# A change to a kernel

A Trainium2 kernel in raw Bass. Each change is traced through the code before it is run; then its result is given, and at the end why.

## The inputs

The reference program's inputs, by name, type and shape:

~~~text
x: float32 [8, 64, 224, 224]
L0_conv_W_id: float32 [64, 64, 3, 3]
L0_conv_b_id: float32 [64]
L0_conv_W_dl: float32 [64, 64]
L0_conv_b_dl: float32 [64]
L0_conv_W_al: float32 [64, 64]
L0_conv_b_al: float32 [64]
L0_conv_W1_low: float32 [4, 64]
L0_conv_W2_low: float32 [64, 4]
L0_conv_W_dh: float32 [192, 192]
L0_conv_b_dh: float32 [192]
L0_conv_W_ah: float32 [192, 192]
L0_conv_b_ah: float32 [192]
L0_conv_W1_high: float32 [12, 192]
L0_conv_W2_high: float32 [192, 12]
L0_conv_W_enc: float32 [64, 256, 3, 3]
L0_conv_b_enc: float32 [64]
~~~

## The kernel

This version passes the check below. Parts that the changes do not touch are left out, as marked.

~~~python
from collections import namedtuple
from contextlib import ExitStack
import numpy as np
import concourse.bass as bass
from concourse import mybir
ALU = mybir.AluOpType
ACT = mybir.ActivationFunctionType
AX = mybir.AxisListType
F32 = mybir.dt.float32
F16 = mybir.dt.float16
B, C, H, W = 8, 64, 224, 224
HW = H * W
G = 32
P = 128
HALF = H // 2
EPS = 1e-5
TAPS = 9
WP = W + 2
R = 8
NB = HALF // R
RH = R + 2
NT = 2 * W
XS = 3
NREC = HALF // 2
# ... lines 25 to 28 left out
LB = B - 1
# ... lines 30 to 32 left out
ER = 8
NE = H // ER
EH = ER + 2
CH = 4
NTILE = W // 4
NI = 6
NODES = [0.0, 0.75, -0.75, 1.5, -1.5]
STEP = 0.75
VW = NI * NTILE
MN = CH * NTILE
EN = ER * W // 2
D_EVEN_AT = 6952
SMALL_AT = 14136
KEPT = HALF - 7 * (1 + 2 + 4)
CG = 8
NGR = C // CG
HR = HALF
# ... lines 50 to 55 stand in the diff
          -0.8037387518059161, 0.49761866763201545, 0.02963552764599851, -0.07576571478927333]
MX = [0, 0, 6, 0, 0, 1, 1, 4, 5, 1, 3, 0, 0, 0, 3, 2]
MY = [0, 1, 0, 5, 2, 0, 2, 0, 0, 6, 0, 4, 6, 3, 5, 2]
NK = len(MX)
NF = 7
SUM_L = float(np.sum(DEC_LO) ** 3)
SUM_H = float(np.sum(DEC_LO) ** 2 * np.sum(DEC_HI))
NG = 2 * NF
# ... lines 64 to 68 left out
def input_transform():
    at = np.array([[p ** k for p in NODES] + [1.0 if k == 3 else 0.0] for k in range(4)])
# ... lines 71 to 77 left out
def constants():
# ... lines 79 to 92 left out
    fw = np.zeros((H, 2, NI, NTILE))
    bt = input_transform()
    for t in range(NTILE):
        for j in range(NI):
# ... lines 97 to 105 stand in the diff
    for p in range(P):
        for k, q in enumerate((p ^ 1, p ^ C, p ^ 1 ^ C)):
# ... lines 108 to 116 left out
    inside = np.zeros((6, 3, 2, NTILE), np.float16)
    for ky in range(3):
        for kind in range(3):
            if 0 <= ky - 1 + (0, 1, H - 1)[kind] < H:
                inside[3 + ky, kind, 0, 0] = 1.0
                inside[3 + ky, kind, 1, NTILE - 1] = 1.0
            else:
                inside[ky, kind] = -1.0
# ... lines 125 to 131 stand in the diff
        "ident": np.concatenate([np.eye(C), np.eye(C)], axis=0).astype(f),
        "pick": pick.astype(f),
        "dsum": dsum.astype(f),
        "inside": inside.reshape(6, 3 * 2 * NTILE),
# ... lines 136 to 142 stand in the diff
        def sem(stack, name):
            return stack.enter_context(nc.semaphore(name))
        ps = top.enter_context(nc.psum_tensor("ps", [P, 8, 512], F32))
        psum = [ps[:, i, :] for i in range(8)]
        partner = sb(top, "partner", [P, 3, P])
        mv_all = sb(top, "mv_all", [P, LB, 2])
        norm_all = sb(top, "norm_all", [P, B, 2])
        w_max = sb(top, "w_max", [P, 1])
        b_id = sb(top, "b_id", [P, 1])
        big = sb(top, "big", [P, 2 * ROWS])
        early, e_map = big[:, 0:2 * SX], big[:, 2 * SX:2 * ROWS]
        rows = [big[0:HALF, k * ROWS:k * ROWS + ROWS].rearrange("w (r s c) -> w r s c", r=HR, s=2) for k in range(2)]
        pool_of = sb(top, "pool_of", [P, C * W])
        e_max = sb(top, "e_max", [P, 4])
        einv = sb(top, "einv", [P, 1])
# ... lines 158 to 160 left out
        rows_out = [sem(top, f"rows_out{k}") for k in range(2)]
        step_in = [sem(top, f"step_in{k}") for k in range(2)]
        with ExitStack() as mid:
            images, ahead = main(nc, x, t, out, ps, psum, sb, sem, top, pool_of, early, e_map, partner, mv_all, norm_all, w_max, unit)
            shared = [sb(mid, f"shared{k}", [P, NI * 3 * C]) for k in range(2)]
            weff = [m[:, :].bitcast(F16).rearrange("p (s i y e) -> p s i y e", s=2, i=NI, y=3) for m in shared]
            late = 2 * SX + 4608
            u32 = big[:, late:late + 2 * NI * 3 * C].rearrange("p (s i y e) -> p s i y e", s=2, i=NI, y=3)
            late += 2 * NI * 3 * C
            b32, bn = [big[:, late + 4 * C * k:late + 4 * C * (k + 1)] for k in range(2)]
            late += 8 * C
            even = big[:, late:late + 4 * C].rearrange("p (k y e) -> p k y e", k=2, y=2)
            b16 = big[:, late:late + 2 * C].bitcast(F16)
            assert late + 4 * C <= ROWS
            xg = [pool_of[0:HALF, GS * g:GS * g + GS].rearrange("h (a c w) -> h a c w", a=2, c=CG) for g in range(NGR)]
            at = [0]
            def carve(lanes, n, dt, pattern, **sizes):
# ... lines 178 to 193 stand in the diff
            assert spot == D_EVEN_AT - 4 * MN and 3 * GS <= spot <= 4 * GS - 7 * C
            ab = carve(P, 4 * MN, F32, "p (k a n) -> p k a n", k=2, a=2)
            d_even = carve(P, 2 * EH * VW, F16, "p (b r s n) -> p b r s n", b=2, r=EH, s=2)
            bw = carve(P, 2 * C, F16, "p (i e) -> p i e", i=4)
            records7 = carve(P, NREC * 6, F32, "p (n k) -> p n k", k=6)
            assert at[0] <= SMALL_AT
            spare = [m[:, TAPS * C:2 * TAPS * C] for m in shared]
# ... lines 201 to 210 left out
            def spread_max(pe):
                pe.wait_ge(emax_part, 5)
                pe.matmul(psum[7][:, 0:P], emx[:, 5:6].broadcast_to((P, P)), partner[:, 0, :], start=True, stop=True).then_inc(emax_all, 1)
            link = Link(cleared, einv_ready, b32_in, act_rows, dve_rows, first_split, emx, emax_part, emax_all, spread_max, sx, stat_in, unit)
            with ExitStack() as pre:
# ... lines 216 to 219 left out
                placed = {"wa_high": spare[1][0:96, 0:6 * C].rearrange("p (g n) -> p g n", g=2),
                          "w2_high": spare[1][0:12, 6 * C:9 * C],
# ... lines 222 to 231 stand in the diff
                    first.sync(sp)
                    maps.sync(sp)
# ... lines 234 to 250 left out
                def _(pool):
                    first.gpsimd(pool)
                    maps.gpsimd(pool)
                    images.gpsimd(pool)
# ... lines 255 to 271 stand in the diff
        fh = sb(s1, "fh", [HALF, 2, NS1])
        records = sb(s1, "records", [HALF, C, 2, 6])
        w32 = shared[0][:, 0:TAPS * C].rearrange("p (t e) -> p t e", t=TAPS)
        wmx = sb(s1, "wmx", [P, 2])
        mhalf = sb(s1, "mhalf", [P, 1])
        lane_var = sb(s1, "lane_var", [P, 1])
# ... lines 278 to 283 stand in the diff
        z = sb(s1, "z", [12, 2])
        sg = sb(s1, "sg", [96, 3])
# ... lines 286 to 291 left out
        at = [2 * C]
# ... lines 293 to 307 left out
        group_in = [sem(top, f"group_in{i}") for i in range(NGR)]
        w_in = sem(top, "w_in")
# ... lines 310 to 315 stand in the diff
        wmax_part = sem(top, "wmax_part")
# ... lines 317 to 325 left out
        row_ready = sem(top, "row_ready")
        normal = sem(top, "normal")
        dch = sem(top, "dch")
        t_done = sem(top, "t_done")
        s_ready = sem(top, "s_ready")
# ... lines 331 to 338 left out
        rows_first = sem(top, "rows_first")
# ... lines 340 to 361 left out
        FIRST = 24
        after = {"mean": 3, "variance": 9, "project": 15, "weigh": 23, "squeeze": 29, "excite": 33, "bias": 39,
                 "weights0": 45, "weights1": 49, "weights2": 53, "weights3": 57}
        stage_at = {n: s for s, n in after.items()}
        small, low_bank = psum[7], psum[6]
        def sync(sp):
            def load(k):
                wc, g = k // NGR, k % NGR
# ... lines 370 to 373 left out
            def write(k):
                wc, hh = part(k)
                sp.wait_ge(act_rows, scalar_rows(C * k + C))
                sp.wait_ge(dve_rows, vector_rows(C * k + C))
# ... lines 378 to 387 stand in the diff
            for s in range(2):
                sp.dma_start(w32[C * s:C * s + C, :, :], t["w_id"]).then_inc(w_in, 16)
                sp.dma_start(b_id[C * s:C * s + C, :], t["b_id"]).then_inc(w_in, 16)
            sp.dma_start(partner[:, :, :], t["partner"]).then_inc(consts_in, 16)
            for n in names:
                sp.dma_start(c3[n][(slice(None),) * len(t[n].shape)], t[n]).then_inc(consts_in, 16)
            for k in range(NGR, 2 * NGR):
# ... lines 395 to 397 left out
                sp.wait_ge(product, C + CG * g + CG)
                sp.wait_ge(measured, g + 1)
# ... lines 400 to 416 stand in the diff
                                 x[1, :, s * HALF + k * CR // 2:s * HALF + (k + 1) * CR // 2, :].rearrange("c h w -> c (h w)"))                      .then_inc(stat_in[k], 16)
            sp.wait_ge(ends_set, 1)
            for k in range(2):
# ... lines 420 to 433 stand in the diff
                for j in js:
                    for wc in range(2):
                        mm = pe.matmul(low_bank[:, j * NG:j * NG + NG], u_sum[:, wc, 2 * j:2 * j + 2, :].rearrange("w u c -> w (u c)"),
                                       c3["gw"][:, wc, :], start=(wc == 0), stop=(wc == 1))
                return mm
            def mean():
# ... lines 440 to 442 left out
                pe.matmul(small[:, 0:C], ones[:, :], mv[:, :, 0], start=True, stop=True).then_inc(mean_done, 1)
            def variance():
                pe.wait_ge(dev_ready, 1)
                pe.matmul(small[:, C:2 * C], ones[:, :], dev[:, 0, :], start=True, stop=True).then_inc(var_done, 1)
# ... lines 447 to 451 left out
            def weigh():
                pe.wait_ge(s_ready, 1)
# ... lines 454 to 459 left out
                mm.then_inc(y_done, 1)
# ... lines 461 to 513 left out
            for k in range(4):
                wc, hh = part(k)
                first = 0 if hh == 0 else N0
                width = N0 if hh == 0 else NS1 - N0
                length = HR + NF if hh == 0 else HR
                for c in range(C):
# ... lines 520 to 522 left out
                    elif n == 2 or hh == 0 and c % CG == 0:
                        pe.wait_ge(group_in[g], 32 * wc + 32)
# ... lines 525 to 536 left out
                    far_out = last_rows(psum[bank][0:HALF, :], 0, length)
                    pe.matmul(far_out, xg[g][:, far, c % CG, :], last_rows(fh[:, far, :], first, length),
# ... lines 539 to 545 stand in the diff
        def scalar(act):
# ... lines 547 to 558 left out
            def bias():
# ... lines 560 to 564 left out
                for j, kx, v in ((0, 0, -1.0), (3, 2, -64 / 27)):
                    for n in range(2):
# ... lines 567 to 579 stand in the diff
                        bank, _ = place(n)
                        act.wait_ge(product, n + 1)
                        length = HR + NF if hh == 0 else HR
                        ps = psum[bank][0:HALF, 0:2 * length].rearrange("w (s r) -> w s r", s=2)
# ... lines 584 to 587 left out
                    if k == LAST:
                        if c + 1 == after["excite"]:
                            excite()
# ... lines 591 to 597 stand in the diff
                        if c in (48, 52):
                            split_hi((c - 48) // 4)
            act.wait_ge(b32_in, 32)
        def vector(dve):
            count = [0]
            def step(ins):
                count[0] += 1
                ins.then_inc(dch, 1)
                dve.wait_ge(dch, count[0])
            def spread(pairs):
                return pairs.unsqueeze(2).broadcast_to((P, G, 2))
            def measure(k, c):
                wc, g = k // NGR, k % NGR
                if c == 0:
                    dve.wait_ge(group_in[g], 32 * wc + 32)
# ... lines 613 to 617 left out
            def aggregate(c):
                if c % CG == 0:
                    dve.wait_ge(measured, NGR + c // CG + 1)
                dve.bn_aggr(mv[:, c, :], records[:, c, :, :].rearrange("p a b -> p (a b)")).then_inc(aggregated, 1)
            gm = gmean.rearrange("p g a -> p (g a)")
            def mean():
# ... lines 624 to 629 stand in the diff
                dve.tensor_tensor(dev[:, 0, :], dev[:, 0, :], mv[:, :, 1], ALU.add).then_inc(dev_ready, 1)
                step(dve.tensor_tensor_reduce(masked[:, 0, :], gm, c3["ident"][:, :], -1.0, 0.0, ALU.mult, ALU.add,
                                              neg_m[:, 0:1]))
            def variance():
# ... lines 634 to 636 left out
                dve.tensor_tensor_reduce(masked[:, 1, :], gvar.rearrange("p g a -> p (g a)"), c3["ident"][:, :],
                                         1.0, 0.0, ALU.mult, ALU.add, lane_var[:, 0:1]).then_inc(var_ready, 1)
            def second_project():
# ... lines 640 to 658 left out
                ins.then_inc(s_ready, 1)
# ... lines 660 to 665 left out
            def weigh():
                dve.wait_ge(y_done, 1)
                for g in range(3):
                    m = C if g == 0 else 96
                    step(dve.tensor_tensor_reduce(junk[0:m, g, :], low_bank[0:m, 200 + NK * g:200 + NK * g + NK],
                                                  c3["pick"][0:m, g, :], 1.0, 0.0, ALU.mult, ALU.add,
                                                  yd[0:m, g:g + 1]))
# ... lines 673 to 680 stand in the diff
                dve.tensor_scalar(z[0:12, 1:2], low_bank[0:12, 257:258], 0.0, None, ALU.max).then_inc(z_ready, 1)
            def excite():
                dve.memset(inside[:, :, :, :], 0.0).then_inc(ends_set, 1)
            def bias():
# ... lines 685 to 694 left out
            def weights(k, part):
                sw, n = k // 2, k % 2
# ... lines 697 to 701 left out
                def node(i, w, p):
                    step(dve.scalar_tensor_tensor(u32[:, sw, i, ys, :], g[:, :, 1, :], p, w, ALU.mult, ALU.add))
# ... lines 704 to 710 stand in the diff
                if part == 1:
                    step(dve.scalar_tensor_tensor(q, g[:, :, 2, :], far * far, u32[:, sw, 0, ys, :], ALU.mult, ALU.add))
# ... lines 713 to 725 left out
            step(dve.memset(yd[:, :], 0.0))
# ... lines 727 to 733 stand in the diff
                                      apply_absolute_value=True).then_inc(wmax_part, 1)
# ... lines 735 to 738 left out
                for c in range(C):
                    n = C * k + c
                    if by_vector(n):
                        bank, _ = place(n)
                        dve.wait_ge(product, n + 1)
                        length = HR + NF if hh == 0 else HR
                        ps = psum[bank][0:HALF, 0:2 * length].rearrange("w (s r) -> w s r", s=2)
# ... lines 746 to 770 left out
            dve.reciprocal(einv[:, :], emx[:, 6:7]).then_inc(einv_ready, 1)
        def gpsimd(pool):
            pool.wait_ge(wmax_part, 1)
            pool.partition_all_reduce(wmx[:, 1:2], wmx[:, 0:1], P, bass.bass_isa.ReduceOp.max).then_inc(wmax_all, 1)
# ... lines 775 to 790 stand in the diff
                pool.wait_ge(s_high, 2 + u)
                pool.tensor_tensor(s_hl[u][:, :, :, 1, :].rearrange("w h r e -> w (h r) e"),
                                   s_in[u].rearrange("w h r e -> w (h r) e"),
                                   s_hl[u][:, :, :, 0, :].rearrange("w h r e -> w (h r) e"), ALU.subtract).then_inc(first_split, 1)
# ... lines 795 to 801 stand in the diff
        CHR, CHN = CR // 2, 2 * NCH
# ... lines 803 to 807 left out
        bias_summed = sem(top, "bias_summed")
# ... lines 809 to 819 stand in the diff
        conv_done = sem(top, "conv_done")
# ... lines 821 to 831 left out
        FIRST = EH - 1
# ... lines 833 to 839 left out
        def fresh(step):
# ... lines 841 to 846 stand in the diff
        def rows_of(u):
            return CH - 1 if u == NU - 1 else CH
# ... lines 849 to 855 left out
        LATE = (ROWS - 2 * SX) // EN
# ... lines 857 to 868 stand in the diff
                if k >= 4:
                    sp.wait_ge(stat_used, k - 3)
                j, c = k // CHN, k % CHN
                for s in range(2):
                    sp.dma_start(sx[k % 4][C * s:C * s + C, :],
                                 x[j + 1, :, s * HALF + c * CHR:s * HALF + c * CHR + CHR, :].rearrange("c h w -> c (h w)"))\
# ... lines 875 to 882 stand in the diff
            sp.wait_ge(dve_rows, 3 * C // 2)
# ... lines 884 to 899 left out
        def tensor(pe):
            def gen(tile, lhs):
                k = tile if tile < FIRST else (tile - FIRST) % ER
                if tile in (0, 1, 1 + CH):
                    pe.wait_ge(first_split, 1 + (tile + CH - 1) // CH)
# ... lines 905 to 907 left out
                if k >= 3:
                    pe.wait_ge(lo_done, tile - 2)
                elif k == 2 and tile >= FIRST + ER:
# ... lines 911 to 929 stand in the diff
                o = o.rearrange("p (r t) -> p r t", t=NTILE)
                column = slice(0, 0) if i in (1, 2) else slice(NTILE - 1, NTILE) if v else slice(0, 1)
# ... lines 932 to 934 left out
                for n, (a, b, kind, cols) in enumerate(parts):
                    m = inside[:, kind:kind + 1, v, cols].broadcast_to((P, b - a, cols.stop - cols.start))
                    mm = pe.matmul(o[:, a:b, cols], bw[:, j, :], m, start=False, stop=(n == len(parts) - 1))
                return mm
            def conv(step, bank, pair):
                n = step % 2
                for place, i in enumerate(pair):
                    o = [psum[bank][C * s:C * s + C, MN * place:MN * place + MN] for s in range(2)]
                    pieces = [(a, b, sw, ky) for a, b in ((0, 0), (0, 1), (1, 0)) for sw in range(2) for ky in range(3)]
# ... lines 944 to 964 left out
            for step in range(NE):
                for k in range(fresh(step)):
                    if step == 0 and k == 4:
# ... lines 968 to 970 left out
                        mm.then_inc(bias_summed, 1)
# ... lines 972 to 975 left out
                pe.wait_ge(lo_done, FIRST + ER * step - (step == NE - 1))
# ... lines 977 to 986 left out
                if fresh(step):
                    pe.wait_ge(lo_done, tile_of(step, 6))
# ... lines 989 to 996 left out
            ahead.conv_rest(pe)
        def scalar(act):
# ... lines 999 to 1005 stand in the diff
                act.copy(s_hl[u % 2][:, :, :, 0, :].rearrange("w h r e -> w (h r) e"),
                         s_in[u % 2].rearrange("w h r e -> w (h r) e")).then_inc(s_high, 1)
            def put(step):
# ... lines 1009 to 1012 left out
                for k in range(4):
                    ins = act.activation(o[:, k, :], z_of(step)[:, k, :], ACT.Identity, scale=e_max[:, k:k + 1], bias=b_id[:, 0:1])
                ins.then_inc(map_done, 1)
# ... lines 1016 to 1022 stand in the diff
                    act.wait_ge(leaky_done, step)
# ... lines 1024 to 1030 left out
            def copy_second(step):
# ... lines 1032 to 1036 left out
                act.activation(ab[:, 1, :, :], ps[:, 5:7, MN:2 * MN], ACT.Identity, bias=shift[:, 0:1]).then_inc(second_copied, 1)
            def high_weights(g):
                act.activation(of_nodes(weff[0], g), of_nodes(u32, g), ACT.Identity, scale=einv[:, 0:1]).then_inc(weights_high, 1)
            def full_weights(g):
                act.activation(of_nodes(u32, g), of_nodes(u32, g), ACT.Identity, scale=einv[:, 0:1]).then_inc(weights_full, 1)
            def bias():
# ... lines 1043 to 1045 left out
                act.activation(bn[0:38, :], b32[0:38, :], ACT.Identity, scale=einv[0:38, 0:1]).then_inc(bias_high, 1)
# ... lines 1047 to 1064 left out
            for step in range(NE):
# ... lines 1066 to 1086 left out
                if step + 1 < NE:
                    act.wait_ge(lo_done, FIRST + ER * step)
# ... lines 1089 to 1096 left out
                if step == 0:
                    split_hi(5)
                    for k in range(4):
                        act.activation(e_max[:, k:k + 1], emx[:, 6:7], ACT.Copy, scale=0.01 * STEP ** k).then_inc(e_max_set, 1)
# ... lines 1101 to 1108 left out
            act.wait_ge(map_done, NE)
        def vector(dve):
# ... lines 1111 to 1118 stand in the diff
                    return
                if i == 0 and k % CHN == 0 and k:
# ... lines 1121 to 1124 left out
                if i == 1:
                    ins.then_inc(stat_used, 1)
                    if k % CHN == CHN - 1:
                        dve.wait_ge(stat_used, k + 1)
                        dve.bn_aggr(mv_all[:, k // CHN, :], records[:, :, :].rearrange("p a b -> p (a b)")).then_inc(aggregated, 1)
# ... lines 1130 to 1134 left out
            def outer(step):
# ... lines 1136 to 1139 left out
                dve.tensor_tensor(z[:, 3, :], psum[4][:, MN:2 * MN], z[:, 3, :], ALU.add).then_inc(z_done, 1)
# ... lines 1141 to 1173 left out
                    stat(now)
                    now += 1
# ... lines 1176 to 1189 stand in the diff
                pool.tensor_tensor(of_nodes(weff[1], g), of_nodes(u32, g), of_nodes(weff[0], g), ALU.subtract).then_inc(weights_low, 1)
            def split_lo(u):
                pool.wait_ge(s_high, u - 1)
                pool.tensor_tensor(s_hl[u % 2][:, :, :, 1, :].rearrange("w h r e -> w (h r) e"),
                                   s_in[u % 2].rearrange("w h r e -> w (h r) e"),
                                   s_hl[u % 2][:, :, :, 0, :].rearrange("w h r e -> w (h r) e"), ALU.subtract).then_inc(s_split, 1)
            def inner(step):
                pool.wait_ge(ab_done, step + 1)
# ... lines 1198 to 1204 stand in the diff
                pool.tensor_tensor(z[:, 0, :], ab[:, 0, 0, :], ab[:, 0, 1, :], ALU.add)
# ... lines 1206 to 1209 left out
            def both_rows(step):
                pool.wait_ge(map_done, step + 1)
                if step % NB in MINIMAL:
                    rows = e_map[:, step * EN:(step + 1) * EN].rearrange("p (g q w) -> p g q w", g=2, q=2)
                    pool.tensor_tensor(rows[:, :, 1, :], rows[:, :, 1, :], rows[:, :, 0, :], ALU.add).then_inc(map_summed, 1)
            def leaky(step):
# ... lines 1216 to 1229 stand in the diff
            pool.wait_ge(bias_high, 1)
            pool.tensor_tensor(bw[32:38, :, :].rearrange("p i e -> p (i e)"), bn[32:38, :], b16[32:38, :], ALU.subtract).then_inc(bias_ready, 1)
# ... lines 1232 to 1268 left out
        def carve(n):
            late[0] += n
            return tail[:, late[0] - n:late[0]]
# ... lines 1272 to 1288 left out
        sums = pooled(AT_S, 2 * CH * W)
# ... lines 1290 to 1304 left out
        small = [SMALL_AT]
# ... lines 1306 to 1354 left out
        up, dn = slice(0, C), slice(C, P)
# ... lines 1356 to 1550 left out
        def product(pe, i, s, v, rows_of, bank, last):
            for kx in range(3):
                for h, u in ((0, 0), (1, 0), (0, 1)):
                    for r in range(2):
                        lanes = slice(C * r, C * r + C)
                        for k in range(2):
                            mm = pe.matmul(psum[bank + r][C * k:C * k + C, 0:NT], wt[i % 2][lanes, h, s, kx, :],
                                           v[u][lanes, rows_of(k), kx:kx + W], start=False, stop=last and kx == 2 and u == 1, skip_group_check=True)
            return mm
# ... lines 1560 to 1794 left out
        ahead = Ahead(load=load, weights_load=weights_load, dummies=dummies, pads=pads, norms=norms, spread=spread, build=build,
                      normed=lambda act: act.wait_ge(normed, 1), high=high, full=full, split=split, edges=edges, root=root_of, partners=partners,
                      sets=sets, spread_rows=spread_rows, clear=clear, first_seed=first_seed, conv_first=conv_first, conv_rest=conv_rest)
# ... lines 1798 to 1812 left out
        b_id=a["b_id"].reshape(C, 1),
# ... lines 1814 to 1835 left out
~~~

## The check

Each version is built for the chip and then run in the instruction-level simulator with its race detector on. The run must end, and the outputs must be finite and agree with the reference within bounds. A version can fail by a data race, a semaphore race, a deadlock, NaN or inf, wrong values, a read of memory that it has not written, or a refusal by the build. The simulator fills memory that was never written with NaN and refuses most reads of bytes that still belong to an earlier tile. The race detector takes semaphore waits and drains, with what follows from them, as order. Queue order serves between TensorE's matmuls and transposes, except in the row-tile case below; on another engine it does not order a compute instruction's write after an earlier compute instruction's read, whatever the distance. It also counts as data races, when nothing orders them, two engines on one PSUM bank and 32-partition quadrant, reads included; two matmuls from different row tiles of one tiling mode into one bank and quadrant; and two Pool instructions in which different Q7 cores both read or both write the same 16 partitions, the cores being counted from each operand's start partition. A wait on an engine's compute instruction covers its earlier compute instructions. Most reads of SBUF or PSUM bytes last written under another tensor's name are refused, padding included.

## Change 1, to the kernel above

~~~diff
--- before.py
+++ after.py
@@ -50,6 +50,9 @@
 GS = 2 * CG * HALF
 SX = CR * W
 ROWS = HR * P
+BLK = 56
+LANES = 64 + BLK
+HT = NTILE // 2
 DEC_LO = [-0.07576571478927333, -0.02963552764599851, 0.49761866763201545, 0.8037387518059161,
           0.29785779560527736, -0.09921954357684722, -0.012603967262037833, 0.0322231006040427]
 DEC_HI = [-0.0322231006040427, -0.012603967262037833, 0.09921954357684722, 0.29785779560527736,
@@ -97,9 +100,12 @@
             if 0 <= 4 * t - 1 + j < W:
                 fw[:, 0, :, t] += low[4 * t - 1 + j][:, None] * bt[:, j]
                 fw[:, 1, :, t] += high[4 * t - 1 + j][:, None] * bt[:, j]
-    fw = fw.reshape(H, 2 * VW)
-    fw_hi = fw.astype(np.float16)
-    fw_lo = (fw - fw_hi.astype(np.float64)).astype(np.float16)
+    fw = fw.reshape(H, 2 * NI, 2, HT).transpose(0, 2, 1, 3).reshape(H, 2 * VW)
+    blocks = np.zeros((2, BLK + 1, 2, 2 * VW))
+    blocks[:, :BLK] = np.roll(fw, 4, axis=0).reshape(2, 2, BLK, 2 * VW).transpose(1, 2, 0, 3)
+    blocks[0, BLK] = fw.sum(axis=0)
+    fw_hi = blocks.astype(np.float16)
+    fw_lo = (blocks - fw_hi.astype(np.float64)).astype(np.float16)
     total = moved.sum(axis=0)
     of_mean = np.outer(total, total).reshape(1, NG * NG).repeat(C, axis=0)
     partner = np.zeros((P, 3, P))
@@ -125,7 +131,7 @@
     f = np.float32
     return {
         "fh": fh.reshape(2, HALF, NS1).transpose(1, 0, 2).astype(f),
-        "fw": np.stack([fw_hi, fw_lo], 1).reshape(2, HALF, 2, 2 * VW).transpose(1, 0, 2, 3),
+        "fw": np.stack([fw_hi, fw_lo], 3),
         "gw": moved.reshape(2, HALF, NG).transpose(1, 0, 2).astype(f),
         "of_mean": of_mean.astype(f),
         "partner": partner.astype(f),
@@ -136,7 +142,7 @@
     }
 def conv_preact(nc, t, out):
     x = t["x"]
-    scratch = nc.dram_tensor("row_filtered", (2, HALF, H, P), F32, kind="Internal").ap()
+    scratch = nc.dram_tensor("row_filtered", (2, 2, BLK + 1, H, P), F32, kind="Internal").ap()
     with ExitStack() as top:
         def sb(stack, name, shape, dt=F32):
             return stack.enter_context(nc.sbuf_tensor(name, shape, dt))
@@ -178,16 +184,16 @@
                 v = pool_of[0:lanes, at[0]:at[0] + n]
                 at[0] += n
                 return (v if dt is F32 else v.bitcast(dt)).rearrange(pattern, **sizes)
-            s_in = [carve(HALF, 2 * CH * P, F32, "w (h r e) -> w h r e", h=2, r=CH) for k in range(2)]
+            s_in = [carve(LANES, 2 * CH * P, F32, "w (h r e) -> w h r e", h=2, r=CH) for k in range(2)]
             scale_row = carve(P, C, F32, "p c -> p c")
-            bias_row = carve(P, 2 * C, F32, "p (s c) -> p s c", s=2)
-            halo_hl = carve(HALF, 2 * P, F16, "w (h k e) -> w h k e", h=2, k=2)
+            at[0] += 2 * C
+            halo_hl = carve(LANES, 2 * P, F16, "w (h k e) -> w h k e", h=2, k=2)
             assert at[0] <= 2 * GS
-            fw = carve(HALF, 2 * 2 * VW, F16, "w (h b n) -> w h b n", h=2, b=2)
+            fw = carve(P, 2 * 2 * VW, F16, "w (h b n) -> w h b n", h=2, b=2)
             assert at[0] <= 3 * GS
-            s_hl = [carve(HALF, 2 * CH * P, F16, "w (h r k e) -> w h r k e", h=2, r=CH, k=2) for k in range(2)]
+            s_hl = [carve(LANES, 2 * CH * P, F16, "w (h r k e) -> w h r k e", h=2, r=CH, k=2) for k in range(2)]
             in_second = at[0] - 2 * CH * P
-            halo = pool_of[0:HALF, in_second:in_second + 2 * P].rearrange("w (h r e) -> w h r e", h=2, r=1)
+            halo = pool_of[0:LANES, in_second:in_second + 2 * P].rearrange("w (h r e) -> w h r e", h=2, r=1)
             assert in_second + 2 * P <= 3 * GS <= at[0]
             inside = carve(P, 3 * NTILE, F16, "p (a b n) -> p a b n", a=3, b=2)
             spot = at[0]
@@ -222,10 +228,10 @@
                           "ident": spare[0][:, 0:C], "wd_low": spare[0][0:C, C:2 * C]}
                 c3 = {n: placed[n] if n in placed else sb(pre, n, list(t[n].shape)) for n in names}
                 first = before_maps(nc, x, t, scratch, psum, sb, sem, rows, rows_out, step_in, xg, pool_of, spot, u_sum, mv, names, c3, partner, fw, halo, s_in,
-                                    s_hl, halo_hl, shared, spare, w_max, b_id, scale_row, bias_row, norm_all, u32, b32, even,
+                                    s_hl, halo_hl, shared, spare, w_max, b_id, scale_row, norm_all, u32, b32, even,
                                     inside, e_max, einv, top, d_even, bw, link)
             maps = encoder(nc, x, t, scratch, rows[1], rows_out, step_in, ps, psum, sb, sem, top, weff, u32, b32, bn, b16, shift, inside, e_max, einv, b_id, early,
-                           e_map, mv_all, fw, s_in, s_hl, halo_hl, d_even, ab, bw, records7, scale_row, bias_row, ahead, link)
+                           e_map, mv_all, fw, s_in, s_hl, halo_hl, d_even, ab, bw, records7, scale_row, ahead, link)
             with nc.Block() as block:
                 @block.sync
                 def _(sp):
@@ -255,17 +261,15 @@
 def scaled_rows(engine, v, scale_row):
     if v.shape[2] in (1, CH):
         vs = v.rearrange("w h r (s c) -> w (h r s) c", s=2)
-        return engine.tensor_tensor(vs, vs, scale_row[0:HALF, :].unsqueeze(1).broadcast_to(tuple(vs.shape)), ALU.mult)
+        return engine.tensor_tensor(vs, vs, scale_row[0:LANES, :].unsqueeze(1).broadcast_to(tuple(vs.shape)), ALU.mult)
     vs = v.rearrange("w h r (s c) -> w h (r s) c", s=2)
-    return engine.tensor_tensor(vs, vs, scale_row[0:HALF, :].unsqueeze(1).unsqueeze(1).broadcast_to(tuple(vs.shape)), ALU.mult)
-def shifted_rows(engine, v, bias_row):
-    bias = bias_row[0:HALF, :, :].rearrange("w s c -> w (s c)").unsqueeze(1)
-    if v.shape[2] in (1, CH):
-        vb = v.rearrange("w h r e -> w (h r) e")
-        return engine.tensor_tensor(vb, vb, bias.broadcast_to(tuple(vb.shape)), ALU.add)
-    return engine.tensor_tensor(v, v, bias.unsqueeze(1).broadcast_to(tuple(v.shape)), ALU.add)
+    return engine.tensor_tensor(vs, vs, scale_row[0:LANES, :].unsqueeze(1).unsqueeze(1).broadcast_to(tuple(vs.shape)), ALU.mult)
+def pieces(wc):
+    return ((2 * wc, 0, 4, 52), (2 * wc + 1, 52, 0, BLK), ((2 * wc + 2) % 4, 52 + BLK, 0, 4))
+def block_rows(scratch, g, n, r, count):
+    return scratch[:, g, 0:n, r:r + count, :].rearrange("h p r e -> p h (r e)")
 def before_maps(nc, x, t, scratch, psum, sb, sem, rows, rows_out, step_in, xg, pool_of, spot, u_sum, mv, names, c3, partner, fw, halo, s_in,
-                s_hl, halo_hl, shared, spare, w_max, b_id, scale_row, bias_row, norm_all, u32, b32, even, inside, e_max, einv,
+                s_hl, halo_hl, shared, spare, w_max, b_id, scale_row, norm_all, u32, b32, even, inside, e_max, einv,
                 top, d_even, bw, link):
     cleared, einv_ready, b32_in, act_rows, dve_rows, first_split, emx, emax_part, emax_all, _, sx, stat_in, unit = link
     with ExitStack() as s1:
@@ -278,6 +282,7 @@
         root = sb(s1, "root", [P, 1])
         newt = sb(s1, "newt", [P, 2])
         neg_m = sb(s1, "neg_m", [P, 1])
+        level = sb(s1, "level", [1, 2, C])
         yd = sb(s1, "yd", [96, 3])
         yb = sb(s1, "yb", [96, 3])
         y = sb(s1, "y", [96, 3])
@@ -310,6 +315,8 @@
         consts_in = sem(top, "consts_in")
         fw_in = sem(top, "fw_in")
         first_in = sem(top, "first_in")
+        level_set = sem(top, "level_set")
+        level_out = sem(top, "level_out")
         product = sem(top, "product")
         measured = sem(top, "measured")
         aggregated = sem(top, "aggregated")
@@ -378,10 +385,12 @@
                 first = 0
                 if k == 2:
                     first = FIRST
-                    sp.dma_start(scratch[wc, :, 0:FIRST, :].rearrange("w r e -> w (r e)"),
-                                 rows[hh][:, 0:FIRST, :, :].rearrange("w r s c -> w (r s c)")).then_inc(rows_first, 16)
-                sp.dma_start(scratch[wc, :, HR * hh + first:HR * hh + HR, :].rearrange("w r e -> w (r e)"),
-                             rows[hh][:, first:HR, :, :].rearrange("w r s c -> w (r s c)")).then_inc(rows_out[hh], 16)
+                    for j, w, p, n in pieces(wc):
+                        sp.dma_start(scratch[j // 2, j % 2, p:p + n, 0:FIRST, :].rearrange("w r e -> w (r e)"),
+                                     rows[hh][w:w + n, 0:FIRST, :, :].rearrange("w r s c -> w (r s c)")).then_inc(rows_first, 16)
+                for j, w, p, n in pieces(wc):
+                    sp.dma_start(scratch[j // 2, j % 2, p:p + n, HR * hh + first:HR * hh + HR, :].rearrange("w r e -> w (r e)"),
+                                 rows[hh][w:w + n, first:HR, :, :].rearrange("w r s c -> w (r s c)")).then_inc(rows_out[hh], 16)
             sp.dma_start(fh[:, :, :], t["fh"]).then_inc(fh_in, 16)
             for k in range(NGR):
                 load(k)
@@ -400,17 +409,21 @@
                 load(k)
             write(1)
             write(2)
+            sp.wait_ge(level_set, 2)
+            for h in range(2):
+                sp.dma_start(scratch[h, 0, BLK:BLK + 1, :, :], level.rearrange("a s c -> a (s c)").unsqueeze(1).broadcast_to((1, H, P))).then_inc(level_out, 16)
             sp.wait_ge(product, LAST * C + 3 * CG)
             sp.wait_ge(measured, 2 * NGR)
-            sp.wait_ge(rows_out[0], 16)
-            sp.wait_ge(rows_first, 16)
-            for wc in range(2):
-                sp.dma_start(halo[:, wc, :, :], scratch[wc, :, 0:1, :]).then_inc(first_in, 16)
+            sp.wait_ge(rows_out[0], 48)
+            sp.wait_ge(rows_first, 48)
+            sp.wait_ge(level_out, 32)
+            for g, n in ((0, BLK + 1), (1, BLK)):
+                lanes = slice(64 * g, 64 * g + n)
+                sp.dma_start(halo[lanes, :, 0, :], block_rows(scratch, g, n, 0, 1)).then_inc(first_in, 16)
                 for u in range(2):
-                    sp.dma_start(s_in[u][:, wc, :, :].rearrange("w r e -> w (r e)"),
-                                 scratch[wc, :, CH * u + 1:CH * u + CH + 1, :].rearrange("w r e -> w (r e)")).then_inc(first_in, 16)
-            sp.dma_start(fw, t["fw"]).then_inc(fw_in, 16)
-            sp.wait_ge(rows_out[0], 32)
+                    sp.dma_start(s_in[u][lanes, :, :, :].rearrange("w h r e -> w h (r e)"), block_rows(scratch, g, n, CH * u + 1, CH)).then_inc(first_in, 16)
+                sp.dma_start(fw[lanes, :, :, :], t["fw"][g, 0:n]).then_inc(fw_in, 16)
+            sp.wait_ge(rows_out[0], 96)
             for k in range(4):
                 for s in range(2):
                     sp.dma_start(sx[k][C * s:C * s + C, :],
@@ -420,14 +433,13 @@
                 sp.dma_start(inside[32 * k:32 * k + 6, :, :, :].rearrange("p a b c -> p (a b c)"), t["inside"]).then_inc(inside_in, 16)
             sp.wait_ge(brow_ready, 4)
             sp.wait_ge(ends_ready, 4)
-            sp.wait_ge(rows_out[0], 32)
+            sp.wait_ge(rows_out[0], 96)
             for lane in (0, 32):
                 sp.dma_start(b32[lane:lane + 6, :], brow.rearrange("a k y i e -> a (k y) (i e)")).then_inc(b32_in, 16)
             for u in range(2):
                 sp.wait_ge(first_split, 2 + u)
-                for wc in range(2):
-                    sp.dma_start(s_in[u][:, wc, :, :].rearrange("w r e -> w (r e)"),
-                                 scratch[wc, :, CH * (u + 2) + 1:CH * (u + 3) + 1, :].rearrange("w r e -> w (r e)"))\
+                for g, n in ((0, BLK + 1), (1, BLK)):
+                    sp.dma_start(s_in[u][64 * g:64 * g + n, :, :, :].rearrange("w h r e -> w h (r e)"), block_rows(scratch, g, n, CH * (u + 2) + 1, CH))\
                       .then_inc(step_in[u], 16)
         def tensor(pe):
             def project(js):
@@ -539,7 +551,7 @@
                               start=False, stop=True).then_inc(product, 1)
                     if k == LAST and c in stage_at:
                         stages[stage_at[c]]()
-            pe.wait_ge(fw_in, 16)
+            pe.wait_ge(fw_in, 32)
             pe.wait_ge(inside_in, 32)
             pe.wait_ge(act_rows, scalar_rows(4 * C - 2))
             pe.wait_ge(dve_rows, vector_rows(4 * C - 2))
@@ -567,13 +579,13 @@
                         g = psum[6 + n][0:1, 0:CUT[n + 1] - CUT[n]].rearrange("p (y x e) -> p y x e", x=3, e=C)
                         act.activation(brow[:, 1, 2 * n:2 + n, j, :], g[:, :, kx, :], ACT.Copy, scale=v).then_inc(ends_ready, 1)
             def split_hi(u):
-                act.wait_ge(normal, 4 + 2 * u)
+                act.wait_ge(normal, 2 + u)
                 act.copy(s_hl[u][:, :, :, 0, :].rearrange("w h r e -> w (h r) e"),
                          s_in[u].rearrange("w h r e -> w (h r) e")).then_inc(s_high, 1)
             for k in range(4):
                 wc, hh = part(k)
                 if k >= 2:
-                    act.wait_ge(rows_out[hh], 16)
+                    act.wait_ge(rows_out[hh], 48)
                 for c in range(C):
                     n = C * k + c
                     if not by_vector(n):
@@ -591,7 +603,7 @@
                         if c == after["bias"] + 1:
                             bias()
                         if c == 44:
-                            act.wait_ge(normal, 2)
+                            act.wait_ge(normal, 1)
                             act.copy(halo_hl[:, :, 0, :], halo[:, :, 0, :]).then_inc(s_high, 1)
                         if c == 52:
                             act.wait_ge(first_split, 1)
@@ -624,6 +636,8 @@
                 dve.wait_ge(mean_done, 1)
                 step(dve.tensor_reduce(pair[:, 0, :], small[:, 0:C].rearrange("p (g a) -> p g a", a=2), AX.X, ALU.add))
                 step(dve.tensor_scalar(gmean[:, :, :], spread(pair[:, 0, :]), 0.5 / HALF, None, ALU.mult))
+                for k, total in enumerate((SUM_L, SUM_H)):
+                    dve.tensor_scalar(level[:, k, :], gm[0:1, :], -total, None, ALU.mult).then_inc(level_set, 1)
                 dve.wait_ge(aggregated, C)
                 step(dve.tensor_tensor(dev[:, 1, :], mv[:, :, 0], gm[0:HALF, :], ALU.subtract))
                 step(dve.tensor_tensor(dev[:, 0, :], dev[:, 1, :], dev[:, 1, :], ALU.mult))
@@ -673,8 +687,6 @@
                 dve.tensor_tensor(y[:, :], yd[:, :], yb[:, :], ALU.add).then_inc(y_ready, 1)
                 dve.wait_ge(spread_done, 1)
                 dve.tensor_copy(scale_row[:, :], small[:, 2 * C:3 * C]).then_inc(row_ready, 1)
-                dve.tensor_scalar(bias_row[:, 0, :], small[:, 3 * C:4 * C], SUM_L, None, ALU.mult).then_inc(row_ready, 1)
-                dve.tensor_scalar(bias_row[:, 1, :], small[:, 3 * C:4 * C], SUM_H, None, ALU.mult).then_inc(row_ready, 1)
             def squeeze():
                 dve.wait_ge(z_done, 1)
                 dve.tensor_scalar(z[0:4, 0:1], low_bank[0:4, 256:257], 0.0, None, ALU.max).then_inc(z_ready, 1)
@@ -704,7 +716,7 @@
                 if part == 0:
                     dve.wait_ge(e_done, 2 + k)
                     dve.wait_ge(emx_set, 1)
-                    dve.wait_ge(rows_out[0], 32)
+                    dve.wait_ge(rows_out[0], 96)
                     dve.tensor_reduce(emx[:, k:k + 1], v, AX.X, ALU.max, apply_absolute_value=True).then_inc(emax_part, 1)
                     step(dve.tensor_copy(u32[:, sw, 0, ys, :], g[:, :, 0, :]))
                     step(dve.scalar_tensor_tensor(s, g[:, :, 2, :], near * near, u32[:, sw, 0, ys, :], ALU.mult, ALU.add))
@@ -727,7 +739,7 @@
             for k in range(4):
                 wc, hh = part(k)
                 if k >= 2:
-                    dve.wait_ge(rows_out[hh], 16)
+                    dve.wait_ge(rows_out[hh], 48)
                 if k == 1:
                     dve.wait_ge(w_in, 64)
                     dve.tensor_reduce(wmx[:, 0:1], w32[:, :, :].rearrange("p a b -> p (a b)"), AX.X, ALU.max,
@@ -775,16 +787,12 @@
             pool.wait_ge(dch, 1)
             pool.wait_ge(var_ready, 1)
             pool.tensor_tensor(root[:, :], lane_var[:, :], mhalf[:, :], ALU.pow).then_inc(root_ready, 1)
-            pool.wait_ge(row_ready, 3)
+            pool.wait_ge(row_ready, 1)
             pool.wait_ge(first_in, 96)
             scaled_rows(pool, halo, scale_row).then_inc(normal, 1)
-            pool.wait_ge(normal, 1)
-            shifted_rows(pool, halo, bias_row).then_inc(normal, 1)
             for u in range(2):
                 scaled_rows(pool, s_in[u], scale_row).then_inc(normal, 1)
-                pool.wait_ge(normal, 3 + 2 * u)
-                shifted_rows(pool, s_in[u], bias_row).then_inc(normal, 1)
-            pool.wait_ge(normal, 6)
+            pool.wait_ge(normal, 3)
             pool.wait_ge(s_high, 1)
             pool.tensor_tensor(halo_hl[:, :, 1, :], halo[:, :, 0, :], halo_hl[:, :, 0, :], ALU.subtract).then_inc(first_split, 1)
             for u in range(2):
@@ -795,7 +803,7 @@
         return Programs(sync, tensor, scalar, vector, gpsimd)
 def encoder(nc, x, t, scratch, rows_last, rows_out, step_in, ps, psum, sb, sem, top, weff, u32, b32, bn, b16, shift, inside, e_max, einv, b_id, early, e_map,
             mv_all,
-            fw, s_in, s_hl, halo_hl, d_even, ab, bw, records, scale_row, bias_row, ahead, link):
+            fw, s_in, s_hl, halo_hl, d_even, ab, bw, records, scale_row, ahead, link):
     cleared, einv_ready, b32_in, act_rows, dve_rows, first_split, emx, _, _, spread_max, sx, stat_in, unit = link
     with ExitStack() as s4:
         d = [d_even, sb(s4, "d_odd", [P, 2, EH, 2, VW], F16)]
@@ -809,11 +817,11 @@
         shift_set = sem(top, "shift_set")
         e_max_set = sem(top, "e_max_set")
         bias_ready = sem(top, "bias_ready")
-        normal = sem(top, "normal4")
         s_ready = sem(top, "s_ready4")
         s_high = sem(top, "s_high")
         s_split = sem(top, "s_split")
         gen_done = sem(top, "gen_done")
+        half_done = sem(top, "half_done")
         hi_done = sem(top, "hi_done")
         lo_done = sem(top, "lo_done")
         carried = sem(top, "carried")
@@ -841,6 +849,10 @@
             return 0 if step == NE - 1 else ER - 1 if step == NE - 2 else ER
         def tile_of(step, k):
             return FIRST + ER * step + k
+        def in_halves(v):
+            return v.rearrange("p s (i b t) -> p b (s i) t", b=2, t=HT)
+        def of_banks(q):
+            return ps[:, q:q + 2, 0:VW].rearrange("p b (m t) -> p b m t", t=HT)
         def banks_of(tile):
             k = tile if tile < FIRST else (tile - FIRST) % ER
             return (0, 2, 5)[k % 3]
@@ -857,12 +869,11 @@
         def sync(sp):
             def load(u):
                 if u == HALF // CH - 1:
-                    sp.wait_ge(rows_out[1], 80)
+                    sp.wait_ge(rows_out[1], 240)
                 sp.wait_ge(s_split, u - 3)
-                for wc in range(2):
-                    sp.dma_start(s_in[u % 2][:, wc, 0:rows_of(u), :].rearrange("w r e -> w (r e)"),
-                                 scratch[wc, :, CH * u + 1:CH * u + 1 + rows_of(u), :].rearrange("w r e -> w (r e)"))\
-                      .then_inc(step_in[u % 2], 16)
+                for g, n in ((0, BLK + 1), (1, BLK)):
+                    sp.dma_start(s_in[u % 2][64 * g:64 * g + n, :, 0:rows_of(u), :].rearrange("w h r e -> w h (r e)"),
+                                 block_rows(scratch, g, n, CH * u + 1, rows_of(u))).then_inc(step_in[u % 2], 16)
             def load_stats(k):
                 if k >= NCK:
                     return
@@ -875,8 +886,9 @@
                       .then_inc(stat_in[k % 4], 16)
             def write(k):
                 r = HR // 4 * k
-                sp.dma_start(scratch[1, :, HR + r:HR + r + HR // 4, :].rearrange("w r e -> w (r e)"),
-                             rows_last[:, r:r + HR // 4, :, :].rearrange("w r s c -> w (r s c)")).then_inc(rows_out[1], 16)
+                for j, w, p, n in pieces(1):
+                    sp.dma_start(scratch[j // 2, j % 2, p:p + n, HR + r:HR + r + HR // 4, :].rearrange("w r e -> w (r e)"),
+                                 rows_last[w:w + n, r:r + HR // 4, :, :].rearrange("w r s c -> w (r s c)")).then_inc(rows_out[1], 16)
             for u in (4, 5):
                 load(u)
             sp.wait_ge(act_rows, 5 * C // 2)
@@ -911,19 +923,23 @@
                     pe.wait_ge(ab_done, (tile - FIRST) // ER)
                 elif tile >= FIRST:
                     pe.wait_ge(lo_done, tile - 1)
-                for sw in range(2):
-                    def tiles(v):
-                        return v.rearrange("p (i t) -> p i t", i=NI)
-                    def both(v):
-                        return tiles(v)[:, :, 2:NTILE].rearrange("p i (h t) -> p i h t", h=2)[:, :, :, 13:27]
-                    o = psum[banks_of(tile) + sw][:, 0:VW]
-                    for k, (a, b) in enumerate(((0, 0), (0, 1), (1, 0))):
-                        v = fw[:, 1, b, sw * VW:sw * VW + VW]
-                        pe.matmul(tiles(o)[:, :, 15:NTILE], lhs[:, 1, a, :], tiles(v)[:, :, 15:NTILE], start=(k == 0), stop=False)
-                    for k, (a, b) in enumerate(((0, 0), (0, 1), (1, 0))):
-                        v = fw[:, 0, b, sw * VW:sw * VW + VW]
-                        pe.matmul(tiles(o)[:, :, 0:15], lhs[:, 0, a, :], tiles(v)[:, :, 0:15], start=False, stop=False)
-                        mm = pe.matmul(both(o), lhs[:, 0, a, :], both(v), start=False, stop=(k == 2))
+                q = banks_of(tile)
+                up, down = slice(0, BLK + 1), slice(64, LANES)
+                def product(lanes, h, k, half, first, count, start, stop):
+                    a, b = ((0, 0), (0, 1), (1, 0))[k]
+                    o, v = [m.rearrange("p (m t) -> p m t", t=HT)[:, :, first:first + count]
+                            for m in (psum[q + half][:, 0:VW], fw[lanes, h, b, half * VW:half * VW + VW])]
+                    return pe.matmul(o, lhs[lanes, h, a, :], v, start=start, stop=stop)
+                for k in range(3):
+                    product(down, 0, k, 0, 0, HT, k == 0, False)
+                    product(up, 1, k, 1, 0, HT // 2, k == 0, False)
+                    mm = product(up, 0, k, 1, HT // 2, HT // 2, False, False)
+                mm.then_inc(half_done, 1)
+                pe.wait_ge(half_done, tile + 1)
+                for k in range(3):
+                    product(up, 0, k, 0, 0, HT // 2, False, False)
+                    product(down, 1, k, 1, 0, HT, False, k == 2)
+                    mm = product(up, 1, k, 0, HT // 2, HT // 2, False, k == 2)
                 mm.then_inc(gen_done, 1)
             def add_bias(o, i, row):
                 j, v = (0, 1, 2, None, None, 3)[i], 1 if i == NI - 1 else 0
@@ -999,7 +1015,7 @@
             def hi(tile, slot, r):
                 act.wait_ge(gen_done, tile + 1)
                 q = banks_of(tile)
-                act.copy(d[slot][:, 0, r, :, :], ps[:, q:q + 2, 0:VW]).then_inc(hi_done, 1)
+                act.copy(in_halves(d[slot][:, 0, r, :, :]), of_banks(q)).then_inc(hi_done, 1)
             def split_hi(u):
                 act.wait_ge(s_ready, u - 1)
                 act.wait_ge(gen_done, CH * (u - 1) + 1)
@@ -1016,7 +1032,7 @@
             def scale(step):
                 act.wait_ge(ab_done, step + 1)
                 if step == LATE - 4:
-                    act.wait_ge(rows_out[1], 80)
+                    act.wait_ge(rows_out[1], 240)
                 if step == NE - 3:
                     act.wait_ge(stat_used, NCK)
                 if step:
@@ -1111,8 +1127,7 @@
             def lo(tile, slot, r):
                 dve.wait_ge(hi_done, tile + 1)
                 q = banks_of(tile)
-                dve.tensor_tensor(d[slot][:, 1, r, :, :], ps[:, q:q + 2, 0:VW], d[slot][:, 0, r, :, :], ALU.subtract)\
-                   .then_inc(lo_done, 1)
+                dve.tensor_tensor(in_halves(d[slot][:, 1, r, :, :]), of_banks(q), in_halves(d[slot][:, 0, r, :, :]), ALU.subtract).then_inc(lo_done, 1)
             def stat(j):
                 k, i = j // 2, j % 2
                 if k >= NCK:
@@ -1176,14 +1191,10 @@
             ahead.split(dve, 1)
             outer(NE - 1)
         def gpsimd(pool):
-            def normal_rows(u, halves=(0, 1)):
+            def normal_rows(u):
                 v = s_in[u % 2][:, :, 0:rows_of(u), :]
-                if 0 in halves:
-                    pool.wait_ge(step_in[u % 2], 32 * (u // 2))
-                    scaled_rows(pool, v, scale_row).then_inc(normal, 1)
-                if 1 in halves:
-                    pool.wait_ge(normal, u - 1)
-                    shifted_rows(pool, v, bias_row).then_inc(s_ready, 1)
+                pool.wait_ge(step_in[u % 2], 32 * (u // 2))
+                scaled_rows(pool, v, scale_row).then_inc(s_ready, 1)
             def low_weights(g):
                 pool.wait_ge(weights_high, g + 1)
                 pool.wait_ge(weights_full, g + 1)
@@ -1198,7 +1209,7 @@
                 if step:
                     pool.wait_ge(leaky_done, step)
                 if step == LATE - 3:
-                    pool.wait_ge(rows_out[1], 80)
+                    pool.wait_ge(rows_out[1], 240)
                 if step == NE - 2:
                     pool.wait_ge(stat_used, NCK)
                 z, side = z_of(step), side_of(step)
@@ -1216,14 +1227,13 @@
                 pool.wait_ge(pos_done, step + 1)
                 pool.tensor_tensor(z_of(step), z_of(step), side_of(step), ALU.add).then_inc(leaky_done, 1)
             normal_rows(2)
-            normal_rows(3, (0,))
+            normal_rows(3)
             pool.wait_ge(gen_done, 1)
             pool.wait_ge(b32_in, 32)
             for a in range(2):
                 pool.memset(d[0][:, a, 0, :, :], 0.0).then_inc(cleared, 1)
             pool.memset(bw[:, :, :], 0.0).then_inc(cleared, 1)
             split_lo(2)
-            normal_rows(3, (1,))
             split_lo(3)
             low_weights(0)
             pool.wait_ge(weights_low, 1)
~~~

### Trace

1. Hunks in order.
- Constants: `BLK = 56`, `LANES = 120`, `HT = 28`.
- `fw` becomes `blocks` (2, 57, 2, 672), rolled by 4, with a sum row at `blocks[0, BLK]`; the table is (2, 57, 2, 2, 672).
- `scratch` becomes (2, 2, 57, 224, 128).
- `s_in`, `halo_hl`, `s_hl`, `halo` go from 112 to 120 lanes, `fw` to 128; `bias_row` is dropped, offsets kept by `at[0] += 2 * C`.
- Call signatures lose `bias_row`.
- `scaled_rows` reads `scale_row[0:LANES]`; `shifted_rows` is removed; `pieces` and `block_rows` are added.
- New tile `level` [1, 2, 64]; semaphores `level_set`, `level_out`.
- `write`: three DMAs in place of one.
- Sync: level DMA to `scratch[h, 0, 56]`; loads into lanes 0:57 and 64:120; `rows_out` waits 48/96; `fw_in` twice.
- PE `fw_in` 32; ACT and DVE waits on `normal` and `rows_out` recounted.
- DVE writes `level`; the `bias_row` writes go.
- Pool: `row_ready` 1, `normal` 3, no shifts.
- Encoder: `half_done`, `in_halves`, `of_banks`, waits of 240, new `load` and `write`.
- `gen` rewritten with two row tiles; `hi` and `lo` use the new views; `normal_rows` has one instruction.

2. Does `pieces` cover `scratch`? wc=0 gives (0,0,4,52), (1,52,0,56), (2,108,0,4); wc=1 gives (2,0,4,52), (3,52,0,56), (0,108,0,4). Each block j gets lanes 0:56 once. Lane p of block j holds column 56j+p-4 mod 224, which is what `np.roll(fw, 4, axis=0)` puts at row 56j+p; j = 2h+g in both `scratch[j // 2, j % 2]` and the reshape `(h, g)` transposed to `(g, p, h)`. Row 56 of g=0 is written for both h by the level DMA; row 56 of g=1 is never written and never read, as `n = BLK` there. The layouts agree.

3. Counts on `rows_out`. Old 16, 32 and 80 were 1, 2 and 5 DMAs of 16. Tripled: 48, 96, 240 = 48 + 4·48. `rows_out[0]` 48 precedes write(2), whose source ACT and DVE fill only after `wait_ge(rows_out[hh], 48)`, so 48 can only be the first three DMAs. `rows_first` is 3·16 = 48. `first_in`: 2 groups × 3 DMAs × 16 = 96, unchanged. `fw_in`: 2·16 = 32. `step_in`: two DMAs per load, 32 as before. `level_out`: 32. Every wait is a full total.

4. `level`: DVE writes it from `gm[0:1]` after `step(...)` on `gmean`, so that read is ordered. `level_set` reaches 2, SP waits for 2 after `write(2)`. DVE runs `mean` as a stage at c = 3 of pass `LAST`, whose value is left out. For k = LAST ≥ 2, DVE needs `rows_out[hh]` 48 from write(0) or write(1), both issued before this wait. No cycle appears in the printed lines. The loads wait on `level_out` 32 before reading row 56.

5. `normal` in the first part: halo gives 1, `s_in[0]` 2, `s_in[1]` 3. ACT waits 1, `2 + u`; Pool waits 3. These match. The removed waits `normal, 1` and `3 + 2 * u` ordered only scale before shift on one buffer. In the encoder `s_ready` counts u-1 after `normal_rows(u)`, as `split_hi` expects. `normal_rows(3)` waits `step_in[1]` 32 as before.

6. Which lanes do the loads write? `lanes = slice(64 * g, 64 * g + n)` gives 0:57 and 64:120. Lanes 57:64 of `halo`, `s_in` and `fw` get no DMA. `scaled_rows(pool, halo, ...)` reads lanes 0:120, 57:64 included. So who wrote those bytes? All are views of `pool_of`. `xg` covers lanes 0:112 at offsets GS·g, GS = 2·8·112 = 1792. `s_in` is at 0:2048, `scale_row` at 2048:2112, `halo_hl` at 2240:2496, `fw` at 2496:3840, `s_hl` at 3840:5888, `halo` at 3840:4096. These lie inside xg[0..3], loaded with `x` under the name `pool_of` (the load lines are left out, but PE reads `xg[g]` on 112 lanes). Lanes 57:64 hold finite old input; lanes 112:120 are written by the g=1 loads. The copies to fp16 of scaled input values stay finite, and `gen` reads only lanes 0:57 and 64:120. No unwritten read follows.

7. Lanes 112:120 were not used by these views before. Does another view hold them? `scale_row` spans 128 lanes at 2048:2112, disjoint in offset. `spot` = 6952 − 896 = 6056 lies above 5888+84. Apart from `halo` over `s_hl`, no overlap among these views; later `pooled` reuse is left out.

8. Pool core rule. `scaled_rows` operands all start at partition 0, as do `split_lo` and the halo subtraction, so core k reads and writes partitions 16k.. throughout. 120 lanes from 0 leaves that mapping intact. Neighbours: scale halo, scale `s_in[0]`, scale `s_in[1]` touch disjoint bytes and only read `scale_row`. Encoder: `normal_rows(3)` on `s_in[1]` follows `normal_rows(2)` on `s_in[0]`; `split_lo(3)` reads `s_in[1]` after `s_high` 2, which follows `s_ready` 2.

9. Row tiles in `gen`. `up` has 57 rows from 0, `down` 56 rows from 64. The Trainium skill, page "PSUM — Partial Sum Buffer", states that different row tiles must not access one bank together. Phase 1: down→bank q, up→q+1. Phase 2: up→q, down→q+1. Between them `mm.then_inc(half_done, 1)` and `wait_ge(half_done, tile + 1)`; the last matmul covers its earlier ones. One increment per tile, so the count holds if `gen` runs in tile order, as `gen_done` already assumes. Next tile: banks 0,1 → 2,3 → 5,6. With FIRST = 9, tile 8 uses 5,6 and tile 9 uses 0,1; tile 16 (k=7) 2,3, tile 17 (k=0) 0,1. Reuse of a bank comes after `lo_done` waits: tile 3 waits 1 (tile 0 read out), tile 17 waits 16, tile 19 reuses 5,6 of tile 14 after tile 17's wait. `conv` matmuls into these banks follow `pe.wait_ge(lo_done, ...)`; entering `gen` after `conv` depends on lines left out.

10. Accumulation bits. Bank q: first matmul has `start`, covers all 336 columns. Bank q+1: `start` on t 0:14 clears the bank's bits on all four quadrants, as that page describes; the t 14:28 matmul at k=0 then overwrites. Later ones add.

11. Values. Tile t reads columns 4t−1..4t+4 of `low`/`high`, whose filter reach is left out. Half 0: all tiles get block 1 (52..107); tiles 0:14 add block 0 (220..223, 0..51), tiles 14:28 add block 2 (108..163). Tile 13 centres on 51..56 within −4..107; tile 14 on 55..60 within 52..163, reach 3 to the left. Half 1: block 3 (164..219); tiles 28:42 add block 2; tiles 42:56 add block 0. Tile 42 reads 167..172, again margin 3. The old split at tile 15/29 (tile 29 reads 115, block start 112) also shows margin 3. Each output gets exactly one `up` product, so the sum row enters once. `level`·scale = −SUM·mean·scale has the form of the old bias; what fills `small[:, 3 * C:4 * C]`, from which the old `bias_row` was made, is left out.

12. Views: `in_halves` maps n = i·56 + b·28 + t to (b, s·6+i, t), and `fw` columns are (half, s i, t); s stride 336 = 6·56 merges. Three free dims are used. `lo` has one PSUM input.

13. No fault is shown by the printed lines. The riskiest new access is the swap of row tiles on banks q and q+1, closed by `pe.wait_ge(half_done, tile + 1)`. Residual risks are `gen` after `conv` on shared banks and stale lanes 57:64. The forecast is a pass.

Verdict before the run: it passes the check (chance of passing: 66 in 100).

### Result

The version passed the check. It also gave the right result on a Trainium2 chip.

## Why change 1 passed

A near version failed with a data race:

~~~text
PsumBankConflict: PSUM bank conflict (core 0): PE WRITE(ps) and the earlier PE WRITE(ps) both use PSUM bank 0, partitions 0-31, and nothing orders them: the earlier instruction is PE instruction #586 and engine PE is only synchronized with PE instructions through #575. PSUM collision: two Tensor Engine matmuls from different row tiles (stationary operands at SBUF partitions 64 and 0, tiling mode 64x128) write the same PSUM bank quadrant (partitions 0-127 and 0-127) without ordering. The PE array runs different row tiles of one tiling mode concurrently; on trn2 this is NRT error 1004 (PSUM_COLLISION) at 4 or more fp32 columns per matmul and silently wrong sums at 1-2 columns.
[cut]
~~~

From that version to this one:

~~~diff
--- before.py
+++ after.py
@@ -822,4 +822,5 @@
         s_split = sem(top, "s_split")
         gen_done = sem(top, "gen_done")
+        half_done = sem(top, "half_done")
         hi_done = sem(top, "hi_done")
         lo_done = sem(top, "lo_done")
@@ -933,7 +934,9 @@
                     product(down, 0, k, 0, 0, HT, k == 0, False)
                     product(up, 1, k, 1, 0, HT // 2, k == 0, False)
-                    product(up, 0, k, 1, HT // 2, HT // 2, False, False)
+                    mm = product(up, 0, k, 1, HT // 2, HT // 2, False, False)
+                mm.then_inc(half_done, 1)
+                pe.wait_ge(half_done, tile + 1)
                 for k in range(3):
-                    product(up, 0, k, 0, 0, HT // 2, False, k == 2)
+                    product(up, 0, k, 0, 0, HT // 2, False, False)
                     product(down, 1, k, 1, 0, HT, False, k == 2)
                     mm = product(up, 1, k, 0, HT // 2, HT // 2, False, k == 2)
~~~

The riskiest place is the rewritten `gen`, which now drives two row tiles, `up` (lanes 0:57) and `down` (lanes 64:120), into the same pair of banks. In the first loop `down` writes bank `q` and `up` writes bank `q + 1`; in the second loop they swap. The Trainium skill, page "PSUM — Partial Sum Buffer", states the deciding rule: different row tiles may not access one bank at once, and software must order them. Queue order does not serve there.

The order comes from `mm.then_inc(half_done, 1)` and `pe.wait_ge(half_done, tile + 1)`. The increment sits on the last matmul of the first loop, and a wait on it covers the earlier ones.

The near version lacked both lines. Its message names two matmuls with stationary operands at SBUF partitions 64 and 0 on bank 0, #586 being the earlier. With banks (0, 1) for tile 0, these are likely a `product(down, 0, k, 0, 0, HT, ...)` and the first `product(up, 0, k, 0, 0, HT // 2, ...)` after the swap. The message and the skill page agree that trn2 raises error 1004 here; no chip run of the near version is shown. The changed `stop` flag is not what the message names. The version with the wait also gave the right result on a chip.

The trace in hindsight. Step 9 decided it, naming the swap and the `half_done` wait. Step 6 is false in one place: `in_second = at[0] - 2 * CH * P` is 5888 − 1024 = 4864, so `halo` lies at 4864:5120, over `s_hl[1]`, not at 3840:4096; it is still inside xg[0..3]. Step 7 has a wrong size: `inside` takes `3 * NTILE` = 168, not 84, and ends exactly at `spot` = 6056, still without overlap. The numbers of step 11 hold: tile 42 gets blocks 3 and 0, and block 3 starts at 164; tile 29 reads 115 with the old block starting at 112. Its "15/29" only leaves out that the old `both` covered tiles 42:56 as well as 15:29. Step 9's tile 8 has k=8, 8%3=2, banks 5,6, correct. Steps 4, 6, 7, 9 and 11 rested on left-out lines (`LAST`, the `xg` loads, `pooled`, `gen` after `conv`, the filter reach). The pass settles those doubts and lanes 57:64.

To carry over. When a change splits matmuls over two row tiles that accumulate into the same PSUM bank, list which row tile writes which bank in each phase. At every swap, look for a TensorE wait or drain that orders it after the earlier matmuls, as a wait on a semaphore increment on the last matmul before it does.
